# A change to a kernel

A Trainium2 kernel in raw Bass. Each change is traced through the code before it is run; then its result is given, and at the end why.

## The inputs

From the reference program:

~~~python
kernel_name = 'mk_gnn_preln_d2_gnn_r8_15b216'
~~~

The reference program's inputs, by name, type and shape:

~~~text
x: float32 [12500, 128]
src: int32 [400000]
dst: int32 [400000]
edge_attr_64: float32 [400000, 64]
edge_type_8: int32 [400000]
edge_weight1: float32 [400000, 1]
L0_gnn_We1: float32 [320, 32]
L0_gnn_be1: float32 [32]
L0_gnn_We2: float32 [32, 128]
L0_gnn_be2: float32 [128]
L0_gnn_Wn1: float32 [256, 64]
L0_gnn_bn1: float32 [64]
L0_gnn_Wn2: float32 [64, 128]
L0_gnn_bn2: float32 [128]
L1_gnn_W: float32 [8, 128, 128]
L1_gnn_b: float32 [8, 128]
~~~

## The kernel

This version passes the check below. Parts that the changes do not touch are left out, as marked.

~~~python
# ... lines 1 to 7 stand in the diff
    ds = bass.ds
    P = 128
    NPAD, D = x.shape
    TPG = 7
    NG = NPAD // (P * TPG)
    NTILE = NG * TPG
    TC = 4
    CH = TC * P
# ... lines 16 to 22 stand in the diff
    R = w_rel.shape[0]
    MAXPASS = (NPAD + W - 1) // W
    TOP = NPAD - W
    EPS = 1e-5
    assert NG % 2 == 0 and NCH % SL == 0 and TC * H1 == P and 2 * H2 == P and 2 * EA == P and 3 * W <= P
    QP = max(q for q in range(1, P + 1) if NCH % q == 0)
    QC = NCH // QP
    p_tab = nc.dram_tensor("p_tab", [NPAD, H1], f32).ap()
    qr_tab = [nc.dram_tensor(f"qr_tab{k}", [NPAD, QR], bf16).ap() for k in range(3)]
    rel_tab = nc.dram_tensor("rel_tab", [NPAD * R, D], f32).ap()
    row_tab = nc.dram_tensor("row_tab", [P, NCH * TC], i32).ap()
# ... lines 34 to 36 left out
    with ctx:
        def sb(name, shape, dt=f32):
            return ctx.enter_context(nc.sbuf_tensor(name, shape, dt))
        def sem(name):
            return ctx.enter_context(nc.semaphore(name))
        def slot_sems(name, n=SL):
            return [sem(f"{name}{k}") for k in range(n)]
        w_node = sb("w_node", [P, P])
        bias_node = sb("bias_node", [P, P])
        w1_pair = sb("w1_pair", [P, 2, P])
        w2_tile = sb("w2_tile", [P, TC, P])
# ... lines 48 to 61 stand in the diff
        least = sb("least", [QP, QC])
# ... lines 63 to 68 stand in the diff
        passes_i = sb("passes_i", [1, 1], i32)
        res = sb("res", [P, NTILE, D])
        agg = sb("agg", [P, NPAD])
        taken = 0
        def in_agg(n, parts=P):
            nonlocal taken
            taken += n
            assert taken <= NPAD
            return agg[0:parts, taken - n:taken]
        dst_rows = in_agg(QC * CH, QP).bitcast(i32).rearrange("q (k e) -> q k e", e=CH)
        etype_i = in_agg(NCH * TC).bitcast(i32)
# ... lines 80 to 88 stand in the diff
        stats = sb("stats", [P, TPG, 6])
        mv = sb("mv", [P, TPG, 2])
        var_eps = sb("var_eps", [P, TPG])
        std = sb("std", [P, TPG])
        rstd = sb("rstd", [P, TPG])
        agg_group = sb("agg_group", [P, TPG * P])
        shared = sb("shared", [P, max(TPG * (P + QR) + 3 * TPG * QR // 2, SL * TC * (EA + H1) + 2 * CH)])
# ... lines 96 to 99 left out
        pqr = in_shared("tables", TPG * P).rearrange("p (j d) -> p j d", d=P)
        qr_res = in_shared("tables", TPG * QR).rearrange("p (j d) -> p j d", d=QR)
        qr_hi, qr_mid, qr_lo = (in_shared("tables", TPG * QR // 2).bitcast(bf16).rearrange("p (j d) -> p j d", d=QR)
                                for _ in range(3))
        ea = [in_shared("edges", TC * EA) for s in range(SL)]
        prow = [in_shared("edges", TC * H1).rearrange("p (t o) -> p t o", o=H1) for s in range(SL)]
# ... lines 106 to 123 stand in the diff
        dstf_landed = sem("dstf_landed")
# ... lines 125 to 137 stand in the diff
        x_landed = slot_sems("x_landed", 2)
        stats_done, aggr_done, eps_added = sem("stats_done"), sem("aggr_done"), sem("eps_added")
        std_done, rstd_done, centred = sem("std_done"), sem("rstd_done"), sem("centred")
        scaled, h_done, res_done = sem("scaled"), sem("h_done"), sem("res_done")
        h_transposed, hT_copied = sem("h_transposed"), sem("hT_copied")
        pqr_ready, pqr_biased = sem("pqr_ready"), sem("pqr_biased")
        hi_done, res1_done, mid_done = sem("hi_done"), sem("res1_done"), sem("mid_done")
        res2_done, lo_done = sem("res2_done"), sem("lo_done")
        tables_stored = sem("tables_stored")
        agg_staged, agg_transposed, mid_added = sem("agg_staged"), sem("agg_transposed"), sem("mid_added")
        rel_ready, rel_biased = slot_sems("rel_ready", 2), slot_sems("rel_biased", 2)
        rel_stored = slot_sems("rel_stored", 2)
        agg_cleared = sem("agg_cleared")
        fin_relu, fin_added = sem("fin_relu"), sem("fin_added")
        out_stored = slot_sems("out_stored", 2)
        pass_ready = sem("pass_ready")
# ... lines 154 to 166 stand in the diff
        pass1_ready, pass1_step = sem("pass1_ready"), sem("pass1_step")
        block = ctx.enter_context(nc.Block())
        class Chunk:
            def __init__(self, m, quad, u):
                self.m, self.slot, q = m, u % SL, quad + u // SL
                self.i = q * SL + self.slot
                self.turn = m * (NCH // SL) + q
                self.n = m * NCH + self.i
        def all_chunks(eng, m, step):
# ... lines 176 to 190 stand in the diff
            eng.wait_ge(passes_set, 1)
            return eng.value_load(passes_i[0:1, 0:1], min_val=1, max_val=MAXPASS)
        def window_start(eng, c):
            return eng.value_load(base_i[0:1, ds(c.i, 1)], min_val=0, max_val=TOP)
        def rel_buffer(it, b, j):
            tile = TPG * b + j
            return tile % 2, it * TPG + tile // 2
        def node_rows(t, group):
            return t[ds(group * (TPG * P), TPG * P), :].rearrange("(j p) d -> p j d", p=P)
        def wide(ap, n):
            p, a = ap.shape
            return ap.rearrange("p (a b) -> p a b", b=1).broadcast_to([p, a, n])
        def tiled(ap, n):
            p, a = ap.shape
            return ap.rearrange("p (b a) -> p b a", b=1).broadcast_to([p, n, a])
        @block.sync
        def _(sp):
            sp.dma_start(dst_rows[:, :, :], dst_c.rearrange("(q k) e -> q k e", q=QP)).then_inc(dst_landed, 16)
            sp.dma_start(rel_f[:, :].bitcast(i32), src_t).then_inc(ids_landed, 16)
            sp.dma_start(etype_i, etype_t).then_inc(ids_landed, 16)
            sp.dma_start(w_f[:, :], weight_t).then_inc(weight_landed, 16)
            sp.dma_start(dst_f[:, :].bitcast(i32), dst_t).then_inc(dstf_landed, 16)
            plain = [
                (w_node[:, 0:H1], we1[0:D, :]),
                (w_node[:, H1:2 * H1], we1[D:2 * D, :]),
                (w_node[:, 2 * H1:P], wn1[0:D, :]),
                (wn1_msg[:, :], wn1[D:2 * D, :]),
# ... lines 218 to 224 stand in the diff
            ] + [
                (w1_pair[b * EA:(b + 1) * EA, q, (2 * q + b) * H1:(2 * q + b + 1) * H1], we1[2 * D:2 * D + EA, :])
                for q in range(2) for b in range(2)
            ] + [(w2_tile[j * H1:(j + 1) * H1, j, :], we2) for j in range(TC)] \
              + [(wn2_half[a * H2:(a + 1) * H2, a, :], wn2) for a in range(2)]
            assert len(plain) + len(in_zeros) == N_CONST
            for there, source in plain:
                sp.dma_start(there, source).then_inc(consts_landed, 16)
            sp.wait_ge(zeroed, 4)
            for there, source in in_zeros:
                sp.dma_start(there, source).then_inc(consts_landed, 16)
# ... lines 236 to 239 left out
            sp.dma_start(range_row[0:1, :], range_d.rearrange("q k -> (q k)").partition_broadcast(1)).then_inc(range_back, 16)
            sp.dma_start(base0[:, :], base_d.rearrange("q k -> (q k)").partition_broadcast(P)).then_inc(range_back, 16)
            sp.wait_ge(rowid_set, 1)
            sp.dma_start(row_tab, rel_f[:, :].bitcast(i32)).then_inc(rowid_stored, 16)
            def load_x(g, b):
                sp.dma_start(x_in[:, b, :, :], node_rows(x, g)).then_inc(x_landed[b], 16)
            def store_tables(g):
                sp.wait_ge(pqr_biased, 2 * g + 2)
                hold(sp)
                sp.wait_ge(lo_done, g + 1)
                hold(sp)
# ... lines 251 to 255 left out
            with sp.Fori(0, NG // 2 - 1) as it:
                for b in range(2):
# ... lines 258 to 260 left out
                    hold(sp)
# ... lines 262 to 265 left out
            passes = number_of_passes(sp)
            def layer0_pass(m):
                sp.wait_ge(pass_ready, m + 1)
                hold(sp)
                def step(c):
                    s = c.slot
# ... lines 272 to 281 stand in the diff
                    for k in range(3):
                        sp.dma_start(qr_w[s][k * W:(k + 1) * W, :], qr_tab[k][ds(start, W), :]).then_inc(qr_landed[s], 16)
                all_chunks(sp, m, step)
            with sp.Fori(0, passes) as m:
                layer0_pass(m)
            with sp.Fori(0, NTILE // 2) as it:
                for b in range(2):
                    sp.wait_ge(rel_biased[b], 2 * it + 2)
                    hold(sp)
                    sp.dma_start(rel_tab[ds((it * 2 + b) * (P * R), P * R), :].rearrange("(p r) o -> p (r o)", r=R),
# ... lines 292 to 295 left out
            passes = number_of_passes(sp)
            def layer1_pass(m):
                def step(c):
                    s = c.slot
                    sp.wait_ge(rows_landed[s], c.turn * (16 * TC))
                    hold(sp)
                    sp.dma_start(idx[s][:, :], row_tab[:, ds(c.i * TC, TC)]).then_inc(idx1_landed[s], 16)
                all_chunks(sp, m, step)
            sp.wait_ge(agg_cleared, 1)
            with sp.Fori(0, passes) as m:
                layer1_pass(m)
            with sp.Fori(0, NG // 2) as it:
                for b in range(2):
                    g = it * 2 + b
                    sp.wait_ge(fin_added, g + 1)
                    hold(sp)
                    sp.dma_start(node_rows(out, g), x_in[:, b, :, :]).then_inc(out_stored[b], 16)
            for b in range(2):
                sp.wait_ge(out_stored[b], 16 * (NG // 2))
        @block.gpsimd
        def _(pool):
            pool.memset(bias_node[:, 0:H1], 0.0).then_inc(zeroed, 1)
# ... lines 318 to 333 stand in the diff
                hold(pool)
                pool.wait_ge(idx_there[s], 16 * c.turn + 16)
                hold(pool)
                for t in range(TC):
                    pool.indirect_dma_start(
                        out=rows_of[s][:, t, :], out_offset=None, in_=table,
# ... lines 340 to 342 left out
            passes = number_of_passes(pool)
            with pool.Fori(0, passes) as m:
                all_chunks(pool, m, lambda c: gather(c, p_tab, prow, h1_summed, idx_landed, prow_landed))
            for b in range(2):
                pool.wait_ge(rel_stored[b], 16 * (NTILE // 2))
            passes = number_of_passes(pool)
            with pool.Fori(0, passes) as m:
                all_chunks(pool, m, lambda c: gather(c, rel_tab, rows, rows_summed, idx1_landed, rows_landed))
        @block.scalar
        def _(act):
            def std_and_hT(k):
# ... lines 354 to 356 left out
                act.activation(hT[:, 0:4 * P], bank[0][:, 0:4 * P], ACT.Copy).then_inc(hT_copied, 1)
                act.wait_ge(h_transposed, 2 * k + 2)
                act.activation(hT[:, 4 * P:TPG * P], bank[1][:, 0:(TPG - 4) * P], ACT.Copy).then_inc(hT_copied, 1)
            with act.Fori(0, NG) as g:
                std_and_hT(g)
                act.wait_ge(pqr_biased, 2 * g + 2)
                act.wait_ge(tables_stored, 64 * g)
                act.activation(qr_hi[:, :, :], pqr[:, :, H1:P], ACT.Copy).then_inc(hi_done, 1)
                act.wait_ge(res1_done, g + 1)
                act.activation(qr_mid[:, :, :], qr_res[:, :, :], ACT.Copy).then_inc(mid_done, 1)
# ... lines 367 to 395 stand in the diff
            for b in range(2):
                act.wait_ge(agg1_added[b], passes * (NCH // 2))
            with act.Fori(0, NG // 2) as it:
                for b in range(2):
                    g = it * 2 + b
                    stage_agg(g + NG, g)
                    act.wait_ge(out_stored[b], 16 * it)
                    for a, (t0, t1) in enumerate(((0, 4), (4, TPG))):
                        act.wait_ge(agg_transposed, 2 * (g + NG) + a + 1)
                        act.activation(x_in[:, b, t0:t1, :],
                                       bank[2 + a][:, 0:(t1 - t0) * P].rearrange("p (j d) -> p j d", d=D), ACT.Relu)\
                           .then_inc(fin_relu, 1)
        @block.vector
        def _(dve):
            dve.wait_ge(dst_landed, 16)
            dve.tensor_reduce(least[:, :], dst_rows[:, :, :].bitcast(u32), AX.X, ALU.min).then_inc(range_set, 1)
            dve.tensor_reduce(most[:, :], dst_rows[:, :, :], AX.X, ALU.max).then_inc(range_set, 1)
            dve.wait_ge(range_set, 2)
            dve.tensor_tensor(most[:, :], most[:, :], least[:, :], ALU.subtract).then_inc(range_set, 1)
            dve.wait_ge(ids_landed, 32)
            dve.scalar_tensor_tensor(out=rel_f[:, :].bitcast(i32), in0=rel_f[:, :].bitcast(i32), scalar=float(R),
# ... lines 417 to 435 stand in the diff
            dve.wait_ge(prep_step, 5)
            dve.tensor_scalar(pass_f[:, :], pass_f[:, :], range_max[0:1, 0:1], None, ALU.is_le).then_inc(prep_step, 1)
            dve.wait_ge(prep_step, 6)
            dve.tensor_reduce(passes_f[:, :], pass_f[:, :], AX.X, ALU.add).then_inc(prep_step, 1)
            dve.wait_ge(prep_step, 7)
            dve.tensor_copy(passes_i[:, :], passes_f[:, :]).then_inc(passes_set, 1)
            def layer_norm(k, source):
                for j in range(TPG):
                    ins = dve.bn_stats(stats[:, j, :], source(j))
                ins.then_inc(stats_done, 1)
                dve.wait_ge(stats_done, k + 1)
                hold(dve)
                for j in range(TPG):
                    ins = dve.bn_aggr(mv[:, j, :], stats[:, j, :])
                ins.then_inc(aggr_done, 1)
# ... lines 451 to 453 left out
                dve.tensor_tensor(h[:, :, :], source(None), wide(mv[:, :, 0], D), ALU.subtract).then_inc(centred, 1)
# ... lines 455 to 458 left out
                dve.scalar_tensor_tensor(out=h[:, :, :], in0=h[:, :, :], scalar=0.0, in1=wide(rstd[:, :], D),
                                         op0=ALU.max, op1=ALU.mult).then_inc(h_done, 1)
            with dve.Fori(0, NG // 2) as it:
                for b in range(2):
                    g = it * 2 + b
                    dve.wait_ge(x_landed[b], 16 * it + 16)
                    layer_norm(g, lambda j: x_in[:, b, :, :] if j is None else x_in[:, b, j, :])
                    dve.wait_ge(h_done, g + 1)
                    dve.tensor_tensor(res[:, ds(g * TPG, TPG), :], h[:, :, :], x_in[:, b, :, :], ALU.add)\
                       .then_inc(res_done, 1)
                    dve.wait_ge(tables_stored, 64 * g)
                    for a, (t0, t1) in enumerate(((0, 4), (4, TPG))):
                        dve.wait_ge(pqr_ready, 2 * g + a + 1)
                        dve.tensor_tensor(pqr[:, t0:t1, :],
                                          bank[2 + a][:, 0:(t1 - t0) * P].rearrange("p (j d) -> p j d", d=P),
                                          tiled(bias_node[:, :], t1 - t0), ALU.add).then_inc(pqr_biased, 1)
                    dve.wait_ge(hi_done, g + 1)
                    dve.tensor_tensor(qr_res[:, :, :], pqr[:, :, H1:P], qr_hi[:, :, :], ALU.subtract).then_inc(res1_done, 1)
                    dve.wait_ge(mid_done, g + 1)
                    dve.tensor_tensor(qr_lo[:, :, :], qr_res[:, :, :], qr_mid[:, :, :], ALU.subtract).then_inc(lo_done, 1)
# ... lines 479 to 529 stand in the diff
                    for a, (t0, t1) in enumerate(((0, 4), (4, TPG))):
                        there = res[:, ds(g * TPG + t0, t1 - t0), :]
                        dve.wait_ge(agg_transposed, 2 * g + a + 1)
                        dve.tensor_tensor(there, there, bank[2 + a][:, 0:(t1 - t0) * P].rearrange("p (j d) -> p j d", d=D),
                                          ALU.add).then_inc(mid_added, 1)
                    dve.wait_ge(mid_added, 2 * g + 2)
                    hold(dve)
                    layer_norm(g + NG, lambda j: res[:, ds(g * TPG, TPG), :] if j is None else
                               res[:, ds(g * TPG + j, 1), :].rearrange("p j d -> p (j d)"))
                    for j in range(TPG):
                        buf, turn = rel_buffer(it, b, j)
                        dve.wait_ge(rel_stored[buf], 16 * turn)
                        for a in range(2):
                            dve.wait_ge(rel_ready[buf], 2 * turn + a + 1)
                            cols = slice(a * 512, a * 512 + 512)
                            dve.tensor_tensor(rel_rows[:, buf, cols], bank[4 + 2 * buf + a][:, :], b_rel_sb[:, cols], ALU.add)\
                               .then_inc(rel_biased[buf], 1)
            dve.wait_ge(agg_staged, NG)
            dve.memset(agg[:, :], 0.0).then_inc(agg_cleared, 1)
            dve.wait_ge(agg_cleared, 1)
            dve.wait_ge(weight_landed, 16)
            dve.tensor_copy(base_f[:, :], base0[:, :]).then_inc(prep_step, 1)
            dve.wait_ge(prep_step, 9)
            with dve.Fori(0, passes) as m:
                for s in range(SL):
                    dve.wait_ge(rows_summed[s], m * (NCH // SL))
                set_windows(m, pass1_step, pass1_ready)
                dve.wait_ge(pass1_ready, m + 1)
                hold(dve)
                def step(c):
                    s = c.slot
                    dve.wait_ge(rows_summed[s], c.turn)
                    for t in range(TC):
                        at = ds(c.i * TC + t, 1)
                        ins = dve.tensor_scalar(hot[s][:, t, :], iota_f[:, 0:W], rel_f[:, at], w_f[:, at],
                                                ALU.is_equal, ALU.mult)
                    ins.then_inc(hot1_built, 1)
                    start = window_start(dve, c)
                    dve.wait_ge(rows_summed[s], c.turn + 1)
                    dve.wait_ge(agg1_added[1 - s % 2], 2 * c.turn + (s + 1) // 2)
                    dve.tensor_tensor(agg[:, ds(start, W)], agg[:, ds(start, W)], bank[6 + s % 2][:, 0:W], ALU.add)\
                       .then_inc(agg1_added[s % 2], 1)
                all_chunks(dve, m, step)
            with dve.Fori(0, NG // 2) as it:
                for b in range(2):
                    g = it * 2 + b
                    dve.wait_ge(fin_relu, 2 * g + 2)
                    dve.tensor_tensor(x_in[:, b, :, :], x_in[:, b, :, :], res[:, ds(g * TPG, TPG), :], ALU.add)\
# ... lines 578 to 587 stand in the diff
                pe.wait_ge(hT_copied, 2 * k)
                for a, (t0, t1) in enumerate(HALVES):
                    for j in range(t0, t1):
                        ins = pe.transpose(bank[a][:, (j - t0) * P:(j - t0 + 1) * P], h[:, j, :], ident[:, :])
                    ins.then_inc(h_transposed, 1)
            def transpose_agg(k, free):
                pe.wait_ge(agg_staged, k + 1)
                free()
                for a, (t0, t1) in enumerate(HALVES):
                    for j in range(t0, t1):
                        ins = pe.transpose(bank[2 + a][:, (j - t0) * P:(j - t0 + 1) * P],
                                           agg_group[:, j * P:(j + 1) * P], ident[:, :])
                    ins.then_inc(agg_transposed, 1)
            with pe.Fori(0, NG) as g:
                transpose_h(g)
                pe.wait_ge(pqr_biased, 2 * g)
                for a, (t0, t1) in enumerate(HALVES):
                    pe.wait_ge(hT_copied, 2 * g + a + 1)
                    for j in range(t0, t1):
# ... lines 607 to 632 stand in the diff
                pe.wait_ge(prow_landed[s], 16 * TC * c.turn + 16 * TC)
# ... lines 634 to 647 stand in the diff
                    cols = slice(a * 2 * P, (a + 1) * 2 * P)
                    pe.matmul(there, wn1_msg[:, :], msg1_sb[:, cols], start=True, stop=False)
# ... lines 650 to 688 stand in the diff
                    transpose_agg(g, lambda: pe.wait_ge(mid_added, 2 * g))
                    transpose_h(g + NG)
                    pe.wait_ge(hT_copied, 2 * (g + NG) + 2)
                    for j in range(TPG):
                        buf, turn = rel_buffer(it, b, j)
                        pe.wait_ge(rel_biased[buf], 2 * turn)
                        for a in range(2):
                            pe.matmul(bank[4 + 2 * buf + a][:, :], hT[:, j * P:(j + 1) * P],
                                      w_rel_sb[:, a * R // 2:(a + 1) * R // 2, :].rearrange("f r o -> f (r o)"),
                                      start=True, stop=True).then_inc(rel_ready[buf], 1)
            def step1(c):
                s = c.slot
                pe.wait_ge(hot1_built, c.n + 1)
                pe.wait_ge(rows_landed[s], 16 * TC * c.turn + 16 * TC)
                pe.wait_ge(agg1_added[s % 2], 2 * c.turn + s // 2)
                for t in range(TC):
                    ins = pe.matmul(bank[6 + s % 2][:, 0:W], rows[s][:, t, :], hot[s][:, t, :],
                                    start=(t == 0), stop=(t == TC - 1))
                ins.then_inc(rows_summed[s], 1)
            with pe.Fori(0, passes) as m:
                all_chunks(pe, m, step1)
            with pe.Fori(0, NG) as g:
                transpose_agg(g + NG, lambda: pe.wait_ge(fin_relu, 2 * g))
    return nc
def kernel(x, src, dst, edge_attr_64, edge_type_8, edge_weight1, L0_gnn_We1, L0_gnn_be1, L0_gnn_We2, L0_gnn_be2,
# ... lines 714 to 718 left out
    nodes, width = x.shape
    edges = src.shape[0]
    group, chunk, tiles, block = 2 * 7 * 128, 512, 4, 4 * 512
    n_pad = -(-nodes // group) * group - nodes
    e_pad = -(-edges // block) * block - edges
    n_chunks = (edges + e_pad) // chunk
    def padded(a, n, value=0):
        a = np.asarray(a)
# ... lines 727 to 732 stand in the diff
        "src_t": by_partition(padded(src, e_pad)),
# ... lines 734 to 741 stand in the diff
    }
    arrays = {f"in_{k}": np.ascontiguousarray(a) for k, a in arrays.items()}
    nc = bacc.Bacc("TRN2", target_bir_lowering=False, num_devices=1)
    args = [nc.dram_tensor(k, a.shape, mybir.dt.from_np(a.dtype), kind="ExternalInput").ap() for k, a in arrays.items()]
    args.append(nc.dram_tensor("out_x", [nodes + n_pad, width], mybir.dt.float32, kind="ExternalOutput").ap())
    gnn_two_layers(nc, *args)
    got = run_bass_kernel_spmd(nc, [arrays], core_ids=[0])
    return got.results[0]["out_x"][:nodes]
~~~

## The check

Each version is built for the chip and then run in the instruction-level simulator with its race detector on. The run must end, and the outputs must be finite and agree with the reference within bounds. A version can fail by a data race, a semaphore race, a deadlock, NaN or inf, wrong values, a read of memory that it has not written, or a refusal by the build. The simulator fills memory that was never written with NaN and refuses most reads of bytes that still belong to an earlier tile.

## Change 1, to the kernel above

~~~diff
--- before.py
+++ after.py
@@ -1,7 +1,7 @@
 import concourse.bass as bass
 from concourse import mybir
 from contextlib import ExitStack
-def gnn_two_layers(nc, x, src_t, dst_t, etype_t, weight_t, dst_c, edge_attr,
+def gnn_two_layers(nc, x, src_t, dst_t, etype_t, weight_t, dst_c, edge_cols,
                    we1, be1, we2, be2, wn1, bn1, wn2, bn2, w_rel, b_rel, out):
     f32, bf16, i32, u32 = mybir.dt.float32, mybir.dt.bfloat16, mybir.dt.int32, mybir.dt.uint32
     ALU, ACT, AX = mybir.AluOpType, mybir.ActivationFunctionType, mybir.AxisListType
@@ -16,7 +16,7 @@
     NCH = dst_c.shape[0]
     SL = 4
     W = 32
-    EA = edge_attr.shape[1]
+    EA = edge_cols.shape[1] // 2
     H1 = we2.shape[0]
     H2 = wn2.shape[0]
     QR = H1 + H2
@@ -48,14 +48,15 @@
         wn1_msg = sb("wn1_msg", [P, H2])
         wn2_half = sb("wn2_half", [P, 2, P])
         be2_col = sb("be2_col", [P, 1])
-        bn2_rows = sb("bn2_rows", [3 * W, TC * D], bf16)
-        ones_b = sb("ones_b", [3 * W, P], bf16)
+        bn2_rep = sb("bn2_rep", [P, TC * D])
         w_rel_sb = sb("w_rel_sb", [P, R, D])
         b_rel_sb = sb("b_rel_sb", [P, R * D])
         ident = sb("ident", [P, P])
-        ident_b = sb("ident_b", [P, P], bf16)
-        iota_i = sb("iota_i", [P, 3 * W], i32)
-        iota_f = sb("iota_f", [P, 3 * W])
+        fold_tiles = sb("fold_tiles", [P, W])
+        iota_i = sb("iota_i", [P, W], i32)
+        iota_f = sb("iota_f", [P, W])
+        row_i = sb("row_i", [3 * W, 1], i32)
+        row_f = sb("row_f", [3 * W, 1])
         dst_f = sb("dst_f", [P, NCH * TC])
         rel_f = sb("rel_f", [P, NCH * TC])
         w_f = sb("w_f", [P, NCH * TC])
@@ -63,6 +64,7 @@
         most = sb("most", [QP, QC])
         base0 = sb("base0", [P, NCH])
         base_f = sb("base_f", [P, NCH])
+        base_c = sb("base_c", [P, NCH])
         base_i = sb("base_i", [P, NCH], i32)
         range_max = sb("range_max", [1, 1])
         passes_f = sb("passes_f", [1, 1])
@@ -80,9 +82,6 @@
         range_row = in_agg(NCH, 1)
         pass_i = in_agg(MAXPASS, 1).bitcast(i32)
         pass_f = in_agg(MAXPASS, 1)
-        bn2_rep = in_agg(TC * D, 3 * W)
-        bn2_res = in_agg(TC * D, 3 * W)
-        bn2_part = in_agg(TC * D // 2, 3 * W).bitcast(bf16)
         x_in = sb("x_in", [P, 2, TPG, D])
         h = sb("h", [P, TPG, D])
         hT = sb("hT", [P, TPG * P])
@@ -106,18 +105,17 @@
         msg1_sb, msg2_sb = (in_shared("edges", CH) for _ in range(2))
         rel_place = sb("rel_place", [P, max(2 * R * D, SL * TC * D)])
         rel_rows = rel_place[:, 0:2 * R * D].rearrange("p (b n) -> p b n", b=2)
+        dst_wide = [rel_place[0:3 * W, s * CH:(s + 1) * CH].bitcast(i32) for s in range(SL)]
         rows = [rel_place[:, s * TC * D:(s + 1) * TC * D].rearrange("p (t d) -> p t d", d=D) for s in range(SL)]
         idx = [sb(f"idx{s}", [P, TC], i32) for s in range(SL)]
         qr_w = [sb(f"qr_w{s}", [3 * W, QR], bf16) for s in range(SL)]
         hot = [sb(f"hot{s}", [P, TC, W]) for s in range(SL)]
-        hot3 = [sb(f"hot3{s}", [P, TC, 3 * W], bf16) for s in range(SL)]
-        eaT = sb("eaT", [P, 2 * P])
         hotT = [sb(f"hotT{s}", [3 * W, CH], bf16) for s in range(2)]
         h1_sb = sb("h1_sb", [P, P])
         h2_sb = sb("h2_sb", [P, 2 * P])
+        tile_sums = sb("tile_sums", [P, D])
         bank = [ctx.enter_context(nc.psum_tensor(f"bank{k}", [P, 512], f32)) for k in range(8)]
-        ps_eaT, ps_hotT_f, ps_h1, ps_msg1, ps_h2, ps_msg2, ps_agg = bank[0:7]
-        ps_hotT = ps_hotT_f[0:3 * W, 0:CH // 2].bitcast(bf16)
+        ps_h1, ps_msg1, ps_h2, ps_msg2, ps_tiles, ps_agg = bank[0:6]
         consts_landed = sem("consts_landed")
         N_CONST = 15 + 2 * TC
         dst_landed = sem("dst_landed")
@@ -125,13 +123,12 @@
         zeroed = sem("zeroed")
         ident_set = sem("ident_set")
         ramps_set = sem("ramps_set")
-        bn2_step = sem("bn2_step")
+        fold_step = sem("fold_step")
         range_set = sem("range_set")
         range_stored = sem("range_stored")
         range_back = sem("range_back")
         prep_step = sem("prep_step")
         ids_landed, weight_landed = sem("ids_landed"), sem("weight_landed")
-        bn2_zeroed, ones_set, agg_zeroed = sem("bn2_zeroed"), sem("ones_set"), sem("agg_zeroed")
         rowid_set = sem("rowid_set")
         rowid_stored = sem("rowid_stored")
         passes_set = sem("passes_set")
@@ -154,13 +151,13 @@
         pass_step = sem("pass_step")
         idx_landed, ea_landed = slot_sems("idx_landed"), slot_sems("ea_landed")
         qr_landed, prow_landed = slot_sems("qr_landed"), slot_sems("prow_landed")
-        ea_transposed, h1_summed = slot_sems("ea_transposed"), slot_sems("h1_summed")
-        h2_summed = slot_sems("h2_summed")
-        hot_transposed, msg1_summed = sem("hot_transposed"), sem("msg1_summed")
-        msg2_summed, chunk_summed = sem("msg2_summed"), sem("chunk_summed")
-        eaT_copied, hotT_copied, hot_built = sem("eaT_copied"), sem("hotT_copied"), sem("hot_built")
-        h1_done, agg_added = sem("h1_done"), sem("agg_added")
-        msg1_done, h2_done, msg2_done = sem("msg1_done"), sem("h2_done"), sem("msg2_done")
+        dst_wide_landed = slot_sems("dst_wide_landed")
+        h1_summed, h2_summed, hot_built = slot_sems("h1_summed"), slot_sems("h2_summed"), slot_sems("hot_built")
+        msg1_summed, msg2_summed = sem("msg1_summed"), sem("msg2_summed")
+        tiles_summed, chunk_summed = sem("tiles_summed"), sem("chunk_summed")
+        h1_done, msg1_done, h2_done = sem("h1_done"), sem("msg1_done"), sem("h2_done")
+        msg2_biased, msg2_done = sem("msg2_biased"), sem("msg2_done")
+        tiles_copied, agg_added = sem("tiles_copied"), sem("agg_added")
         idx1_landed, rows_landed = slot_sems("idx1_landed"), slot_sems("rows_landed")
         hot1_built, rows_summed = sem("hot1_built"), slot_sems("rows_summed")
         agg1_added = slot_sems("agg1_added", 2)
@@ -176,15 +173,18 @@
             with eng.Fori(0, NCH // SL) as quad:
                 for u in range(SL):
                     step(Chunk(m, quad, u))
-        def pipelined(eng, m, head, step, tail):
-            head(Chunk(m, 0, 0))
-            with eng.Fori(0, NCH // SL - 1) as quad:
-                for u in range(1, SL + 1):
-                    step(Chunk(m, quad, u), Chunk(m, quad, u - 1), Chunk(m, quad, u + 1))
-            q = NCH // SL - 1
-            for u in range(1, SL):
-                step(Chunk(m, q, u), Chunk(m, q, u - 1), Chunk(m, q, u + 1) if u < SL - 1 else None)
-            tail(Chunk(m, q, SL - 1))
+        def pipelined(m_, eng, step):
+            Q = NCH // SL
+            at = lambda quad, u: Chunk(m_, quad, u)
+            step(at(0, 0), None, None, at(0, 1))
+            step(at(0, 1), at(0, 0), None, at(0, 2))
+            with eng.Fori(0, Q - 1) as quad:
+                for u in range(2, SL + 2):
+                    step(at(quad, u), at(quad, u - 1), at(quad, u - 2), at(quad, u + 1))
+            step(at(Q - 1, 2), at(Q - 1, 1), at(Q - 1, 0), at(Q - 1, 3))
+            step(at(Q - 1, 3), at(Q - 1, 2), at(Q - 1, 1), None)
+            step(None, at(Q - 1, 3), at(Q - 1, 2), None)
+            step(None, None, at(Q - 1, 3), None)
         def hold(eng):
             eng.nop(nofuse=True)
         def number_of_passes(eng):
@@ -218,7 +218,7 @@
                 (be2_col[:, :], be2.rearrange("(p o) -> p o", o=1)),
                 (w_rel_sb[:, :, :], w_rel.rearrange("r f o -> f r o")),
                 (b_rel_sb[:, :], b_rel.rearrange("r o -> (r o)").partition_broadcast(P)),
-            ] + [(bn2_rep[:, t * D:(t + 1) * D], bn2.partition_broadcast(3 * W)) for t in range(TC)]
+            ] + [(bn2_rep[:, t * D:(t + 1) * D], bn2.partition_broadcast(P)) for t in range(TC)]
             in_zeros = [
                 (bias_node[:, H1:2 * H1], be1.partition_broadcast(P)),
                 (bias_node[:, 2 * H1:P], bn1.partition_broadcast(P)),
@@ -272,10 +272,13 @@
                     sp.wait_ge(prow_landed[s], c.turn * (16 * TC))
                     hold(sp)
                     sp.dma_start(idx[s][:, :], src_t[:, ds(c.i * TC, TC)]).then_inc(idx_landed[s], 16)
-                    sp.wait_ge(ea_transposed[s], c.turn)
+                    sp.wait_ge(h1_summed[s], c.turn)
                     hold(sp)
-                    sp.dma_start(ea[s][:, :], edge_attr[ds(c.i * CH, CH), :].rearrange("(p t) f -> p (t f)", t=TC))\
-                      .then_inc(ea_landed[s], 16)
+                    sp.dma_start(ea[s][:, :], edge_cols[ds(c.i, 1), :, :].rearrange("c p n -> (c p) n")).then_inc(ea_landed[s], 16)
+                    sp.wait_ge(hot_built[s], c.turn)
+                    hold(sp)
+                    sp.dma_start(dst_wide[s], dst_c[ds(c.i, 1), :].rearrange("c e -> (c e)").partition_broadcast(3 * W))\
+                      .then_inc(dst_wide_landed[s], 16)
                     start = window_start(sp, c)
                     sp.wait_ge(h2_summed[s], c.turn)
                     hold(sp)
@@ -318,16 +321,14 @@
             pool.memset(w1_pair[:, :, :], 0.0).then_inc(zeroed, 1)
             pool.memset(w2_tile[:, :, :], 0.0).then_inc(zeroed, 1)
             pool.memset(wn2_half[:, :, :], 0.0).then_inc(zeroed, 1)
-            pool.memset(bn2_rows[:, :], 0.0).then_inc(bn2_zeroed, 1)
-            pool.memset(ones_b[:, :], 1.0).then_inc(ones_set, 1)
-            pool.iota(iota_i[:, :], [[0, 3], [1, W]], base=0, channel_multiplier=0).then_inc(ramps_set, 1)
+            pool.iota(iota_i[:, :], [[1, W]], base=0, channel_multiplier=0).then_inc(ramps_set, 1)
+            for k in range(3):
+                pool.iota(row_i[k * W:(k + 1) * W, :], [[0, 1]], base=0, channel_multiplier=1).then_inc(ramps_set, 1)
+            pool.memset(ident[:, :], 0.0).then_inc(ident_set, 1)
+            pool.wait_ge(ident_set, 1)
+            pool.affine_select(out=ident[:, :], in_=ident[:, :], compare_op=ALU.not_equal, fill=1.0, base=0,
+                               pattern=[[-1, P]], channel_multiplier=1).then_inc(ident_set, 1)
             pool.iota(pass_i[:, :], [[W, MAXPASS]], base=0, channel_multiplier=0).then_inc(ramps_set, 1)
-            pool.memset(ident[:, :], 0.0).then_inc(ident_set, 1)
-            pool.memset(ident_b[:, :], 0.0).then_inc(ident_set, 1)
-            pool.wait_ge(ident_set, 2)
-            for m in (ident, ident_b):
-                pool.affine_select(out=m[:, :], in_=m[:, :], compare_op=ALU.not_equal, fill=1.0, base=0,
-                                   pattern=[[-1, P]], channel_multiplier=1).then_inc(ident_set, 1)
             def gather(c, table, rows_of, used, idx_there, landed):
                 s = c.slot
                 pool.wait_ge(used[s], c.turn)
@@ -367,29 +368,32 @@
             def relu_h2(c):
                 act.wait_ge(h2_summed[c.slot], c.turn + 1)
                 act.activation(h2_sb[:, :], ps_h2[:, 0:2 * P], ACT.Relu).then_inc(h2_done, 1)
-            def relu_msg2(c):
-                act.wait_ge(msg2_summed, c.n + 1)
-                act.activation(msg2_sb[:, :], ps_msg2[:, :], ACT.Relu).then_inc(msg2_done, 1)
+            def copy_tile_sums(c):
+                act.wait_ge(tiles_summed, c.n + 1)
+                act.activation(tile_sums[:, :], ps_tiles[:, 0:D], ACT.Copy).then_inc(tiles_copied, 1)
             def relu_msg1(c):
                 act.wait_ge(msg1_summed, c.n + 1)
                 act.activation(msg1_sb[:, :], ps_msg1[:, :], ACT.Relu, bias=be2_col[:, 0:1]).then_inc(msg1_done, 1)
+            def relu_msg2(c):
+                act.wait_ge(msg2_biased, c.n + 1)
+                act.activation(msg2_sb[:, :], msg2_sb[:, :], ACT.Relu).then_inc(msg2_done, 1)
             act.wait_ge(consts_landed, 16 * N_CONST)
             passes = number_of_passes(act)
-            def head(c):
-                relu_msg1(c)
-            def step(c, before, after):
-                relu_h2(before)
-                relu_msg2(before)
-                relu_msg1(c)
-            def tail(c):
-                relu_h2(c)
-                relu_msg2(c)
+            def step(c, before, before2, after):
+                if before:
+                    relu_h2(before)
+                if before2:
+                    copy_tile_sums(before2)
+                if c:
+                    relu_msg1(c)
+                if before:
+                    relu_msg2(before)
             with act.Fori(0, passes) as m:
-                pipelined(act, m, head, step, tail)
+                pipelined(m, act, step)
             def stage_agg(k, g):
                 act.wait_ge(agg_transposed, 2 * k)
                 act.activation(agg_group[:, :], agg[:, ds(g * (TPG * P), TPG * P)], ACT.Copy).then_inc(agg_staged, 1)
-            act.wait_ge(agg_added, passes * NCH)
+            act.wait_ge(agg_added, passes * NCH + 1)
             with act.Fori(0, NG) as g:
                 stage_agg(g, g)
                 std_and_hT(g + NG)
@@ -417,19 +421,16 @@
                                      in1=etype_i, op0=ALU.mult, op1=ALU.add).then_inc(rowid_set, 1)
             dve.wait_ge(dstf_landed, 16)
             dve.tensor_copy(dst_f[:, :], dst_f[:, :].bitcast(i32)).then_inc(prep_step, 1)
-            dve.wait_ge(ramps_set, 2)
+            dve.wait_ge(ramps_set, 5)
             dve.tensor_copy(iota_f[:, :], iota_i[:, :]).then_inc(prep_step, 1)
+            dve.tensor_copy(row_f[:, :], row_i[:, :])
             dve.tensor_copy(pass_f[:, :], pass_i[:, :]).then_inc(prep_step, 1)
+            dve.wait_ge(ident_set, 2)
+            dve.tensor_tensor(fold_tiles[:, :], ident[:, 0:W], ident[:, W:2 * W], ALU.add).then_inc(fold_step, 1)
+            for t in range(2, TC):
+                dve.wait_ge(fold_step, t - 1)
+                dve.tensor_tensor(fold_tiles[:, :], fold_tiles[:, :], ident[:, t * W:(t + 1) * W], ALU.add).then_inc(fold_step, 1)
             dve.wait_ge(consts_landed, 16 * N_CONST)
-            dve.wait_ge(bn2_zeroed, 1)
-            source = bn2_rep
-            for k in range(3):
-                dve.tensor_copy(bn2_part[:, :], source[:, :]).then_inc(bn2_step, 1)
-                dve.wait_ge(bn2_step, 3 * k + 1)
-                dve.tensor_copy(bn2_rows[k * W:k * W + 1, :], bn2_part[k * W:k * W + 1, :]).then_inc(bn2_step, 1)
-                dve.tensor_tensor(bn2_res[:, :], source[:, :], bn2_part[:, :], ALU.subtract).then_inc(bn2_step, 1)
-                dve.wait_ge(bn2_step, 3 * k + 3)
-                source = bn2_res
             dve.wait_ge(range_back, 32)
             dve.tensor_reduce(range_max[:, :], range_row[:, :], AX.X, ALU.max).then_inc(prep_step, 1)
             dve.tensor_scalar_add(base0[:, :], base0[:, :], -float(W)).then_inc(prep_step, 1)
@@ -479,51 +480,51 @@
             def set_windows(m, step, ready):
                 dve.tensor_scalar_add(base_f[:, :], base_f[:, :], float(W)).then_inc(step, 1)
                 dve.wait_ge(step, 2 * m + 1)
-                dve.tensor_scalar_min(base_i[:, :], base_f[:, :], float(TOP)).then_inc(step, 1)
+                dve.tensor_scalar_min(base_c[:, :], base_f[:, :], float(TOP)).then_inc(step, 1)
                 dve.wait_ge(step, 2 * m + 2)
+                dve.tensor_copy(base_i[:, :], base_c[:, :])
                 dve.tensor_tensor(rel_f[:, :].rearrange("p (c t) -> p c t", t=TC), dst_f[:, :].rearrange("p (c t) -> p c t", t=TC),
-                                  wide(base_i[:, :], TC), ALU.subtract).then_inc(ready, 1)
+                                  wide(base_c[:, :], TC), ALU.subtract).then_inc(ready, 1)
             dve.wait_ge(rowid_stored, 16)
-            dve.memset(agg[:, :], 0.0).then_inc(agg_zeroed, 1)
-            dve.wait_ge(agg_zeroed, 1)
+            dve.memset(agg[:, :], 0.0).then_inc(agg_added, 1)
             dve.tensor_copy(base_f[:, :], base0[:, :]).then_inc(prep_step, 1)
             dve.wait_ge(prep_step, 8)
             passes = number_of_passes(dve)
             def build_hot(c):
+                s = c.slot
                 offset = rel_f[:, ds(c.i * TC, TC)]
-                dve.tensor_tensor(hot3[c.slot][:, :, :], tiled(iota_f[:, :], TC), wide(offset, 3 * W), ALU.is_equal)
-                dve.tensor_tensor(hot[c.slot][:, :, :], tiled(iota_f[:, 0:W], TC), wide(offset, W), ALU.is_equal)\
-                   .then_inc(hot_built, 1)
-            def copy_transposes(c):
-                dve.wait_ge(ea_transposed[c.slot], c.turn + 1)
-                dve.tensor_copy(eaT[:, :], ps_eaT[:, 0:2 * P]).then_inc(eaT_copied, 1)
-                dve.wait_ge(hot_transposed, c.n + 1)
-                dve.tensor_copy(hotT[c.slot % 2][:, :], ps_hotT).then_inc(hotT_copied, 1)
+                dve.tensor_tensor(hot[s][:, :, :], tiled(iota_f[:, 0:W], TC), wide(offset, W), ALU.is_equal)
+                dve.wait_ge(dst_wide_landed[s], 16 * c.turn + 16)
+                hold(dve)
+                dve.tensor_scalar(hotT[s % 2][:, :], dst_wide[s], base_c[0:3 * W, ds(c.i, 1)], row_f[:, 0:1],
+                                  ALU.subtract, ALU.is_equal).then_inc(hot_built[s], 1)
             def relu_h1(c):
                 dve.wait_ge(h1_summed[c.slot], c.turn + 1)
                 dve.tensor_scalar_max(h1_sb[:, :], ps_h1[:, 0:P], 0.0).then_inc(h1_done, 1)
             def add_chunk(c):
                 start = window_start(dve, c)
                 dve.wait_ge(chunk_summed, c.n + 1)
-                dve.wait_ge(agg_added, c.n)
+                dve.wait_ge(agg_added, c.n + 1)
                 dve.tensor_tensor(agg[:, ds(start, W)], agg[:, ds(start, W)], ps_agg[:, 0:W], ALU.add).then_inc(agg_added, 1)
-            def head(c):
-                build_hot(c)
-                copy_transposes(c)
-                build_hot(Chunk(c.m, 0, 1))
-                relu_h1(c)
-            def step(c, before, after):
-                copy_transposes(c)
-                if after is not None:
+            def bias_msg2(c):
+                dve.wait_ge(msg2_summed, c.n + 1)
+                dve.tensor_tensor(msg2_sb[:, :], ps_msg2[:, :], bn2_rep[:, :], ALU.add).then_inc(msg2_biased, 1)
+            def step(c, before, before2, after):
+                if c:
+                    relu_h1(c)
+                if after:
                     build_hot(after)
-                relu_h1(c)
-                add_chunk(before)
+                if before2:
+                    add_chunk(before2)
+                if before:
+                    bias_msg2(before)
             with dve.Fori(0, passes) as m:
                 dve.wait_ge(chunk_summed, m * NCH)
                 set_windows(m, pass_step, pass_ready)
                 dve.wait_ge(pass_ready, m + 1)
                 hold(dve)
-                pipelined(dve, m, head, step, add_chunk)
+                build_hot(Chunk(m, 0, 0))
+                pipelined(m, dve, step)
             with dve.Fori(0, NG // 2) as it:
                 for b in range(2):
                     g = it * 2 + b
@@ -578,10 +579,9 @@
                        .then_inc(fin_added, 1)
         @block.tensor
         def _(pe):
-            pe.wait_ge(ident_set, 4)
+            pe.wait_ge(ident_set, 2)
             pe.wait_ge(consts_landed, 16 * N_CONST)
-            pe.wait_ge(ones_set, 1)
-            pe.wait_ge(bn2_step, 9)
+            pe.wait_ge(fold_step, TC - 1)
             HALVES = ((0, 4), (4, TPG))
             def transpose_h(k):
                 pe.wait_ge(h_done, k + 1)
@@ -607,26 +607,13 @@
                         ins = pe.matmul(bank[2 + a][:, (j - t0) * P:(j - t0 + 1) * P],
                                         hT[:, j * P:(j + 1) * P], w_node[:, :], start=True, stop=True)
                     ins.then_inc(pqr_ready, 1)
-            def transposes(c):
+            def sum_h1(c):
                 s = c.slot
                 pe.wait_ge(ea_landed[s], 16 * c.turn + 16)
-                pe.wait_ge(eaT_copied, c.n)
                 for q in range(2):
-                    ins = pe.transpose(ps_eaT[:, q * P:(q + 1) * P], ea[s][:, q * P:(q + 1) * P], ident[:, :])
-                ins.then_inc(ea_transposed[s], 1)
-                pe.wait_ge(hot_built, c.n + 1)
-                pe.wait_ge(hotT_copied, c.n)
-                for t in range(TC):
-                    ins = pe.transpose(ps_hotT[:, t * P:(t + 1) * P], hot3[s][:, t, :], ident_b[:, :])
-                ins.then_inc(hot_transposed, 1)
-            def sum_h1(c):
-                s = c.slot
-                pe.wait_ge(h1_done, c.n)
-                pe.wait_ge(eaT_copied, c.n + 1)
-                for q in range(2):
-                    pe.matmul(ps_h1[:, 0:P], w1_pair[:, q, :], eaT[:, q * P:(q + 1) * P], start=(q == 0), stop=False)
+                    pe.matmul(ps_h1[:, 0:P], w1_pair[:, q, :], ea[s][:, q * P:(q + 1) * P], start=(q == 0), stop=False)
                 pe.wait_ge(qr_landed[s], 48 * c.turn + 48)
-                pe.wait_ge(hotT_copied, c.n + 1)
+                pe.wait_ge(hot_built[s], c.turn + 1)
                 for t in range(TC):
                     pe.matmul(ps_h1[t * H1:(t + 1) * H1, 0:P], qr_w[s][:, 0:H1], hotT[s % 2][:, t * P:(t + 1) * P],
                               start=False, stop=False)
@@ -634,14 +621,12 @@
                 pe.matmul(ps_h1[:, 0:P], prow[s][:, :, :].rearrange("p t o -> p (t o)"), ident[:, :], start=False, stop=True)\
                   .then_inc(h1_summed[s], 1)
             def sum_msg1(c):
-                pe.wait_ge(msg1_done, c.n)
                 pe.wait_ge(h1_done, c.n + 1)
                 for t in range(TC):
                     ins = pe.matmul(ps_msg1[:, t * P:(t + 1) * P], w2_tile[:, t, :], h1_sb[:, :], start=True, stop=True)
                 ins.then_inc(msg1_summed, 1)
             def sum_h2(c):
                 s = c.slot
-                pe.wait_ge(h2_done, c.n)
                 pe.wait_ge(msg1_done, c.n + 1)
                 for a in range(2):
                     there = ps_h2[a * H2:(a + 1) * H2, 0:2 * P]
@@ -650,39 +635,38 @@
                     ins = pe.matmul(there, qr_w[s][:, H1:QR], hotT[s % 2][:, cols], start=False, stop=True)
                 ins.then_inc(h2_summed[s], 1)
             def sum_msg2(c):
-                pe.wait_ge(msg2_done, c.n)
                 pe.wait_ge(h2_done, c.n + 1)
-                pe.matmul(ps_msg2[:, :], ones_b[:, :], bn2_rows[:, :], start=True, stop=False)
                 for t in range(TC):
                     a, b = t // 2, t % 2
                     ins = pe.matmul(ps_msg2[:, t * P:(t + 1) * P], h2_sb[:, b * P:(b + 1) * P], wn2_half[:, a, :],
-                                    start=False, stop=(t == TC - 1))
+                                    start=True, stop=True)
                 ins.then_inc(msg2_summed, 1)
-            def sum_chunk(c):
-                pe.wait_ge(agg_added, c.n)
+            def sum_tiles(c):
                 pe.wait_ge(msg2_done, c.n + 1)
                 for t in range(TC):
-                    ins = pe.matmul(ps_agg[:, 0:W], msg2_sb[:, t * P:(t + 1) * P], hot[c.slot][:, t, :],
-                                    start=(t == 0), stop=(t == TC - 1))
-                ins.then_inc(chunk_summed, 1)
+                    ins = pe.matmul(ps_tiles[t * W:(t + 1) * W, 0:D], hot[c.slot][:, t, :], msg2_sb[:, t * P:(t + 1) * P],
+                                    start=True, stop=True)
+                ins.then_inc(tiles_summed, 1)
+            def sum_chunk(c):
+                pe.wait_ge(tiles_copied, c.n + 1)
+                pe.wait_ge(agg_added, c.n + 1)
+                pe.matmul(ps_agg[:, 0:W], tile_sums[:, :], fold_tiles[:, :], start=True, stop=True).then_inc(chunk_summed, 1)
             passes = number_of_passes(pe)
-            def head(c):
-                transposes(c)
-                sum_h1(c)
-                sum_msg1(c)
-            def step(c, before, after):
-                transposes(c)
-                sum_h2(before)
-                sum_h1(c)
-                sum_msg2(before)
-                sum_msg1(c)
-                sum_chunk(before)
-            def tail(c):
-                sum_h2(c)
-                sum_msg2(c)
-                sum_chunk(c)
+            def step(c, before, before2, after):
+                if before:
+                    sum_h2(before)
+                if c:
+                    sum_h1(c)
+                if before2:
+                    sum_tiles(before2)
+                if c:
+                    sum_msg1(c)
+                if before2:
+                    sum_chunk(before2)
+                if before:
+                    sum_msg2(before)
             with pe.Fori(0, passes) as m:
-                pipelined(pe, m, head, step, tail)
+                pipelined(m, pe, step)
             with pe.Fori(0, NG // 2) as it:
                 for b in range(2):
                     g = it * 2 + b
@@ -727,6 +711,11 @@
         return np.concatenate([a, np.full((n,) + a.shape[1:], value, a.dtype)])
     def by_partition(a):
         return np.ascontiguousarray(a.reshape(n_chunks, chunk // tiles, tiles).transpose(1, 0, 2).reshape(chunk // tiles, -1))
+    def tile_major(a):
+        return a.reshape(n_chunks, chunk // tiles, tiles).transpose(0, 2, 1).reshape(n_chunks, chunk)
+    def edge_columns(a):
+        a = a.reshape(n_chunks, chunk // tiles, 2, 2, a.shape[1])
+        return a.transpose(0, 3, 4, 2, 1).reshape(n_chunks, 2 * a.shape[-1], 2 * chunk // tiles)
     dst_pad = padded(dst, e_pad, -1)
     arrays = {
         "x": padded(x, n_pad),
@@ -734,8 +723,8 @@
         "dst_t": by_partition(dst_pad),
         "etype_t": by_partition(padded(edge_type_8, e_pad)),
         "weight_t": by_partition(padded(np.asarray(edge_weight1)[:, 0], e_pad)),
-        "dst_c": dst_pad.reshape(n_chunks, chunk),
-        "edge_attr": padded(edge_attr_64, e_pad),
+        "dst_c": tile_major(dst_pad),
+        "edge_cols": edge_columns(padded(edge_attr_64, e_pad)),
         "we1": L0_gnn_We1, "be1": L0_gnn_be1, "we2": L0_gnn_We2, "be2": L0_gnn_be2,
         "wn1": L0_gnn_Wn1, "bn1": L0_gnn_bn1, "wn2": L0_gnn_Wn2, "bn2": L0_gnn_bn2,
         "w_rel": L1_gnn_W, "b_rel": L1_gnn_b,
~~~

### Trace

1. Hunks in order.
- `edge_attr` becomes `edge_cols`; `EA = shape[1] // 2`.
- `bn2_rows`, `ones_b`, `ident_b` go; new `bn2_rep` [P,512], `fold_tiles`, `row_i`, `row_f`, `base_c`; `iota` shrinks to W.
- bn2 views in `agg` go; `dst_wide[s]` is a view in `rel_place`; `tile_sums` is new; banks 0..5 are h1, msg1, h2, msg2, tiles, agg.
- Semaphores: `fold_step`, `dst_wide_landed`, per-slot `hot_built`, `tiles_summed`, `tiles_copied`, `msg2_biased`.
- `pipelined` becomes three deep (c, before, before2, after).
- SP: `ea` waits on `h1_summed`; new `dst_wide` load.
- Pool: three row iotas, reordered.
- ACT: `copy_tile_sums`, in-place `relu_msg2`, `agg_added` target +1.
- DVE: `row_f`, `fold_tiles`, `base_c`, memset counts on `agg_added`, `hotT` built directly, `bias_msg2`.
- PE: transposes and several reuse waits go; `sum_tiles`, new `sum_chunk`.
- Host: `tile_major`, `edge_columns`.

2. Order in step n. PE: h2(n-1), h1(n), tiles(n-2), msg1(n), chunk(n-2), msg2(n-1). DVE: relu_h1(n), build(n+1), add(n-2), bias(n-1). ACT: relu_h2(n-1), copy_tiles(n-2), relu_msg1(n), relu_msg2(n-1). `at(quad, u)` for u=2..5 gives c = 4q+2..4q+5; the loop ends at c = 4(Q-1)+1, and the tail goes on at 4(Q-1)+2. Every chunk gets each stage once. Each wait names a producer earlier in this order: tiles(n-2) needs relu_msg2(n-2) from ACT step n-1, which needs bias(n-2) from DVE step n-1, which needs msg2(n-2) from PE step n-1. build(n+1) needs SP's `dst_wide`(n+1); before it SP waits on `h2_summed` of chunk n-4 and `h1_summed`, `hot_built` of n-3. No cycle.

3. Removed PE waits, one by one.
- `h1_done >= c.n` before sum_h1(n): sum_msg1(n-1) already waited `h1_done >= n`. Closed.
- `msg1_done >= c.n` before sum_msg1(n): sum_h2(n-1) waits `msg1_done >= n` earlier in the step.
- `h2_done >= c.n` before sum_h2(n-1): sum_msg2(n-2), last in step n-1, waited `h2_done >= n-1`, which is relu_h2(n-2).
- `msg2_done` before sum_msg2(n-1): `ps_msg2` was read by bias(n-2); sum_tiles(n-2) waits `msg2_done >= n-1`, which follows `msg2_biased`. For chunk 0 of a later pass the tail's tiles(last) covers it.
- `ps_tiles`: tiles(n-2) follows chunk(n-3), which waited `tiles_copied >= n-2`.
- `ps_agg`: chunk(c) waits `agg_added >= c.n+1`; memset gives 1, add(k) gives k+2, so this is add(c-1). ACT's `passes*NCH + 1` matches.

4. SBUF reuse across engines. The Trainium skill, page "TensorE: Matmul & The Clock Gate", states that matmuls start and end in program order, so a later PE increment covers earlier matmul reads.
- `h1_sb` write relu_h1(n) waits h1(n), after msg1(n-1).
- `msg1_sb` write waits msg1(n), after h2(n-1).
- `h2_sb` write relu_h2(n-1) waits h2(n-1), after msg2(n-2).
- `msg2_sb` write bias(n-1) waits msg2(n-1), after tiles(n-2), itself after relu_msg2(n-2).
- `tile_sums` write waits tiles(n-2), after chunk(n-3).
- `hotT[(n+1)%2]` in build(n+1): last readers h1(n-1), h2(n-1). relu_h1(n) just before waits `h1_summed` of n, and h2(n-1) precedes h1(n). Closed.
- `hot[(n+1)%4]`: last reader tiles(n-3), PE step n-1, before h1(n).
- build(0) of pass m: `chunk_summed >= m*NCH` follows tiles(last); h2(last) is earlier still.
- `ea[s]` waits `h1_summed[s] >= turn`; `dst_wide[s]` waits `hot_built[s] >= turn`. In `rel_place`, `rel_rows` is written after `agg_transposed`, which follows `agg_added` complete and so every build.

5. Does `hot` reach PE ordered? Its `tensor_tensor` carries no increment; `hot_built[s]` rides on the next DVE instruction. The passing `hot3`/`hot` pair and `layer_norm` loops signal with the last instruction only, and the reader here is tiles(n), which further follows bias(n) via `msg2_done`, several DVE completions later. Held.

6. New same-engine pairs on DVE. The Trainium skill, page "VectorE: DVE Perf Modes", warns that a read directly after a write on DVE needs a semaphore.
- `row_f` copy has no increment; the next copy gives `prep_step` 3, and DVE waits `prep_step >= 5` long before build(0).
- `base_i` copy: follows `wait_ge(step, 2m+2)` on `base_c`; no increment, but the next `tensor_tensor` increments `ready`, on which SP and DVE wait before `value_load`. Overwrite in pass m+1: DVE's own loads are earlier in its queue; SP's loads precede the `qr_w` DMAs that `chunk_summed` covers.
- `base_c` rewrite versus build's read: `chunk_summed` follows h1(last), which waited `hot_built`.
- memset of `agg` lost `wait_ge(agg_zeroed)`: add(0) waits `agg_added >= 1`. The following `base_f` copy touches other bytes. Earlier readers of `agg` views are covered by `prep_step` and `rowid_stored`.
- fold chain: `fold_step` 1, 2, 3 with waits 1, 2; PE waits 3.

7. Semaphore counts. `ramps_set`: 1+3+1 = 5, waited at 5. `ident_set`: 2, with a wait between. `prep_step` increments are unchanged: 3, then 4, 5. `consts_landed` count unchanged. `dst_wide_landed[s]` has one DMA in flight per slot. The `range_stored` lines 236 to 239 are left out.

8. Values. `row_i[k*32+w]`: the iota is sliced at partitions 0, 32, 64 with `channel_multiplier=1`, intended w; whether the channel counts from the slice start the Trainium skill does not say. `hotT[kW+w, t*128+p] = (dst - base == w)`; `tile_major` puts edge p*4+t at t*128+p, matching `by_partition`. Padded dst -1 gives a negative difference and a zero column; min and max per chunk ignore order. `edge_columns`: edge = p*4+2q+b, output [b*EA+f, q*128+p], equal to the old `eaT`; EA = 128//2 = 64. tiles: out[t*32+w, d] = sum over p of hot*msg2; `fold_tiles[t*32+w, w'] = (w==w')`; chunk gives [d, w]. Same sum as before. `base_c` holds min(base, TOP) in f32, same numbers.

9. PSUM flags. msg2 and tiles use single start/stop matmuls on disjoint columns or quadrants, nothing accumulates. Output at partition 96 with 32 columns is a legal start, with the `hotT` matmuls into `ps_h1[96:128]` of the same shape. All use K=128 or the earlier K=96. Bank reuse at the phase edge: bank 0 writes follow `hT_copied`; banks 2, 3 follow `tables_stored`-side waits through `qr_landed`; later phases follow `agg_staged`.

10. Operands. `tensor_scalar` on i32 `dst_wide` with two f32 pointer scalars, all from partition 0, bf16 out: legal, exact below 2^24. `bias_msg2` has one PSUM input. Space per partition: added 2048+128+512+8+4·NCH; removed 1024+256+256+512+3072+1024 = 6144. Net growth only if NCH exceeds about 860.

11. Weighing. No certain fault appears. The riskiest new access is the `hotT[s % 2]` write in build(n+1), closed by `dve.wait_ge(h1_summed[c.slot], c.turn + 1)` in relu_h1(n). Lesser risks: the increment-free `row_f` and `base_i` copies, and the sliced iota. The forecast is a pass.

Verdict before the run: it passes the check (chance of passing: 70 in 100).

### Result

The version failed with a data race.

~~~text
RaceCondition: Serialization hazard (Pool instruction with Q7 core 2 writing SBUF partitions 32-47 then Pool instruction with Q7 core 0 writing SBUF partitions 32-47): the earlier instruction is Pool instruction #10 and engine Pool is only synchronized with Pool instructions through #4 when the current instruction issues; two Q7 cores both reading, or both writing, the same 16 SBUF partitions at the same time can corrupt data and hang the Pool engine (seen on trn2 hardware). Make the Pool engine wait for the earlier instruction's completion before it issues the current one.
Earlier instruction:
I-531 :  PL Iota out=[dt.int32@iota_i_set:[[32, 128], [1, 32]]] pattern=[[1, 32]] base=0 channel_multiplier=0  update:S[ramps_set]++1
Current instruction:
I-533 :  PL Iota out=[dt.int32@row_i_set+32:[[1, 32], [1, 1]]] pattern=[[0, 1]] base=0 channel_multiplier=1  update:S[ramps_set]++1
~~~

## Trying a fix

The message names two unsynchronized Pool iotas. The earlier, #10, fills `iota_i` on all 128 partitions, so Q7 core 2 writes partitions 32-47. The current one is the k = 1 pass of `pool.iota(row_i[k * W:(k + 1) * W, :]`. It starts at partition 32; cores are counted from there, so core 0 writes partitions 32-47. No wait separates them, and Pool is synchronized only through #4. The new sliced iotas set this off. The same slip follows: `pool.memset(ident[:, :], 0.0)` returns partitions 32-47 to core 2, and 64-79 to core 4, while a slice may still run. With the instructions in this order, a repair can make Pool wait on both sides of the slices. The three slices use disjoint partitions and need no wait between them. `ramps_set` already counts 1 before them and 4 after.

~~~diff
--- before.py
+++ after.py
@@ -323,6 +323,8 @@
             pool.memset(wn2_half[:, :, :], 0.0).then_inc(zeroed, 1)
             pool.iota(iota_i[:, :], [[1, W]], base=0, channel_multiplier=0).then_inc(ramps_set, 1)
+            pool.wait_ge(ramps_set, 1)
             for k in range(3):
                 pool.iota(row_i[k * W:(k + 1) * W, :], [[0, 1]], base=0, channel_multiplier=1).then_inc(ramps_set, 1)
+            pool.wait_ge(ramps_set, 4)
             pool.memset(ident[:, :], 0.0).then_inc(ident_set, 1)
             pool.wait_ge(ident_set, 1)
~~~

The first wait ends #10 and, since each core works in order, the memsets before it; the second ends all three slices before `ident` is cleared. Every later `ramps_set` increment is issued after the wait it could disturb, and the DVE target of 5 still holds. No space is added. The remaining risk is a fault hidden behind this early stop, in the three-deep pipeline or the sliced iota's values. The trace found those paths closed, so a pass is more likely than not. Chance of passing: 77 in 100.

The patched version passed the check.

The run confirms that completion waits on both sides of the slices end the reported race, and that the build and values pass in the simulator; the patched version was not run on a chip. It cures the fault and gives up Pool overlap at two points. Neither wait was tested alone. The forecast's "The trace found those paths closed" is too wide: step 8 left open whether the iota's channel counts from the slice start.

## Why change 1 failed

The deciding rule, that two Q7 cores must not both read or both write the same 16 partitions at once, comes from the message, which reports corruption and hangs seen on trn2. The Trainium skill, page "GPSIMD Engine Reference", states that consecutive Pool instructions are no barrier between cores. Before the change every printed Pool memset and iota started at partition 0, so each partition kept one core in those instructions.

The trace in hindsight. No step examined the neighbours of the row iotas on Pool. Step 1 noted "Pool: three row iotas, reordered"; step 6 checked "New same-engine pairs on DVE" only; step 7 counted "`ramps_set`: 1+3+1 = 5, waited at 5", correct, but that wait orders only the DVE reader. Step 8 saw "the iota is sliced at partitions 0, 32, 64" and asked only about values. The printed Pool block showed five instructions with no wait between them, whose outputs start at partitions 0, 0, 32, 64 and 0.

Step 11's "No certain fault appears" was therefore false, and its ranking of the `hotT` write as the riskiest access missed the Pool block. Its "sliced iota" risk concerned values. The patched version keeps that iota, the increment-free `row_f` and `base_i` copies and the `hotT` write unchanged, so the simulator accepts them.

To carry over. When a change adds or moves a Pool compute instruction, compare the start partition of each operand with those of the Pool instructions before and after it, since the cores are counted from there. Where two such instructions would both read, or both write, the same partitions through different cores, check that the earlier one is known to have completed before Pool issues the later one, even when they touch different tensors.
